# A change to a kernel

A Trainium2 kernel in Tile. Each change is traced through the code before it is run; then its result is given, and at the end why.

## The inputs

From the reference program:

~~~python
kernel_name = 'mk_conv_attn_hybrid_d4_conv_nchw256_e68af1'
~~~

The reference program's inputs, by name, type and shape:

~~~text
x: float32 [4, 256, 32, 32]
L0_conv_norm_g: float32 [256]
L0_conv_norm_b: float32 [256]
L0_conv_in_w: float32 [772, 256]
L0_conv_conv_w: float32 [512, 4]
L0_conv_conv_b: float32 [512]
L0_conv_dt_bias: float32 [4]
L0_conv_A_log: float32 [4]
L0_conv_Dp: float32 [4]
L0_conv_rms_w: float32 [256]
L0_conv_out_w: float32 [256, 256]
L0_conv_se1_w: float32 [64, 256]
L0_conv_se1_b: float32 [64]
L0_conv_se2_w: float32 [256, 64]
L0_conv_se2_b: float32 [256]
L1_conv_g_w: float32 [1, 256]
L1_conv_g_b: float32 [1]
L1_conv_theta_w: float32 [1, 256]
L1_conv_theta_b: float32 [1]
L1_conv_phi_w: float32 [1, 256]
L1_conv_phi_b: float32 [1]
L1_conv_w_w: float32 [256, 1]
L1_conv_w_b: float32 [256]
L1_conv_bn_gamma: float32 [256]
L1_conv_bn_beta: float32 [256]
L2_attn_Wq: float32 [256, 256]
L2_attn_bq: float32 [256]
L2_attn_Wk: float32 [256, 256]
L2_attn_bk: float32 [256]
L2_attn_Wv: float32 [256, 256]
L2_attn_bv: float32 [256]
L2_ffn_Wg: float32 [256, 8]
L2_ffn_bg: float32 [8]
L2_ffn_W1: float32 [8, 256, 1024]
L2_ffn_b1: float32 [8, 1024]
L2_ffn_W2: float32 [8, 1024, 256]
L2_ffn_b2: float32 [8, 256]
L3_attn_W_qk: float32 [2, 256, 256]
L3_attn_b_qk: float32 [2, 256]
L3_attn_W_v: float32 [256, 256]
L3_attn_b_v: float32 [256]
L3_attn_gamma: float32 [256]
L3_attn_beta: float32 [256]
L3_ffn_U_i: float32 [256, 256]
L3_ffn_V_i: float32 [256, 256]
L3_ffn_b_i: float32 [256]
L3_ffn_U_f: float32 [256, 256]
L3_ffn_V_f: float32 [256, 256]
L3_ffn_b_f: float32 [256]
L3_ffn_U_c: float32 [256, 256]
L3_ffn_V_c: float32 [256, 256]
L3_ffn_b_c: float32 [256]
L3_ffn_U_o: float32 [256, 256]
L3_ffn_V_o: float32 [256, 256]
L3_ffn_b_o: float32 [256]
~~~

## The kernel

This version passes the check below. Parts that the changes do not touch are left out, as marked.

~~~python
from contextlib import ExitStack
from types import SimpleNamespace
import concourse.bass as bass
import concourse.tile as tile
from concourse import mybir
from concourse._compat import with_exitstack
from concourse.masks import make_identity, make_lower_triangular, make_upper_triangular
F32 = mybir.dt.float32
BF16 = mybir.dt.bfloat16
I32 = mybir.dt.int32
AF = mybir.ActivationFunctionType
ALU = mybir.AluOpType
AX = mybir.AxisListType
PSUM = bass.MemoryType.PSUM
DRAM = bass.MemoryType.DRAM
P = 128
B = 4
L = 1024
T = B * L
D = 256
C = D // P
W = 512
NBLK = T // W
BPI = L // W
NT = T // P
TPI = L // P
TPB = W // P
EPS = 1e-5
NH = 4
HD = 64
NXBC = 4
DCONV = 4
NSE = 64
E = 8
# ... lines 35 to 38 left out
NE = NT - TPI
EARLY = (2 * NE * P - E * (TW - 1)) // TW
TILES = (2 * T + E * (P - 1)) // TW - EARLY
# ... lines 42 to 71 left out
def _setup(s):
# ... lines 73 to 75 left out
    rows = s.const.tile([P, NROW], F32, name="rows")
# ... lines 77 to 83 left out
    s.ident = s.const.tile([P, P], F32, name="ident")
    make_identity(nc, s.ident)
    s.upper = s.const.tile([P, P], F32, name="upper")
    make_upper_triangular(nc, s.upper, diag=True)
    s.lower = s.const.tile([P, P], F32, name="lower")
    make_lower_triangular(nc, s.lower, diag=False)
    s.ones = s.const.tile([P, P], F32, name="ones")
    nc.vector.memset(s.ones, 1.0)
# ... lines 92 to 94 left out
    s.power = s.const.tile([P, TPI], F32, name="power")
    nc.vector.memset(s.power, -0.5)
    s.xn = s.dram.tile([T + P, D + 2], F32, name="xn")
    s.xn_early = s.dram.tile([NE * P, D + 2], F32, name="xn_early")
    s.acc = s.dram.tile([T + P, D], F32, name="acc")
    zero = s.const.tile([P, D + 2], F32, name="zero")
    nc.gpsimd.memset(zero, 0.0)
    for v in (s.xn, s.acc):
# ... lines 103 to 115 left out
def _normalise(s, pool, dst, src, mv):
    _scaled(s, dst, src, mv, _rstd(s, pool, mv))
def _rstd(s, pool, mv):
    n = mv.shape[1]
    rstd = pool.tile([P, n], F32, name=f"rstd{n}", bufs=3)
    s.nc.gpsimd.tensor_scalar_add(rstd, mv[:, :, 1], EPS)
    s.nc.gpsimd.tensor_tensor(rstd, rstd, s.power[:, :n], ALU.pow)
    return rstd
def _scaled(s, dst, src, mv, rstd):
    for j in range(dst.shape[1]):
        s.nc.vector.tensor_scalar(
            dst[:, j, :], src[:, j, :], mv[:, j, 0:1], rstd[:, j : j + 1],
            ALU.subtract, ALU.mult,
        )
def _turn(s, p, src, k):
    for j in range(src.shape[1]):
        s.nc.tensor.transpose(p[:, j, :], src[:, j, bass.ts(k, P)], s.ident)
def _layer0_and_1(s):
    nc, tc = s.nc, s.tc
    off = DCONV - 1
    with ExitStack() as ctx:
        keep = ctx.enter_context(tc.tile_pool(name="l0_keep", bufs=1))
        w = keep.tile([P, C, NW["w_l0"]], F32, name="w_l0")
        nc.scalar.dma_start(w, s.d["w_l0"].rearrange("(k p) n -> p k n", p=P))
        se2 = keep.tile([NSE, D], F32, name="se2")
        nc.scalar.dma_start(se2, s.d["w_se2"])
        wide = keep.tile([P, 2, D], F32, name="wide")
# ... lines 143 to 145 left out
        v = SimpleNamespace(
            w_zdt=w[:, :, :ZDT], w_xbc=w[:, :, ZDT : ZDT + 512], w_out=w[:, :, 772:1028],
            w_se1=w[:, :, 1028:1092], se2=se2, se2_b=wide[:, 0, :], beta=wide[:, 1, :],
            out_t=keep.tile([P, C, D], F32, name="out_t"),
            w_in=keep.tile([P, C, NSE], F32, name="w_in"),
            three=keep.tile([P, C, 3], F32, name="three"),
            of_x=keep.tile([P, NT, C, 3], F32, name="of_x"),
            of_y=keep.tile([P, NT, 3], F32, name="of_y"),
            xbc=[keep.tile([P, NXBC, off + L], F32, name=f"xbc{b}") for b in range(B)],
# ... lines 155 to 160 stand in the diff
        with tc.tile_pool(name="conv", bufs=2, side="right") as conv, ExitStack() as body:
            _project(s, v, keep, conv)
            v.dt, v.decay, v.total, v.tail = v.decays
            s.w_l2 = _weights(s, "w_l2")
            tc.keep_in_program_order(s.w_load)
            pools = SimpleNamespace(
                scan=body.enter_context(tc.tile_pool(name="ssm", bufs=2)),
# ... lines 168 to 171 left out
            for b in range(B):
                for c in range(TPI):
                    _scan(s, v, pools, b, c)
                    _by_channel(s, v, pools, b, c)
                    if b == 0 and c % 2 == 0:
                        _convolve_last(s, v, pools, conv, c // 2)
                    if b == 0 and c == TPI - 1:
                        _out_weights(s, v, pools)
                    if b > 0 and c == 1:
                        held = _attention(s, v, pools, b - 1)
                    if b > 0 and c >= TPI // 2:
                        n = 1 if b == B - 1 else 2
                        for j in range(n * (c - TPI // 2), n * (c - TPI // 2 + 1)):
                            _out(s, v, pools, b - 1, j, held, "p_o")
            beside = [
                lambda j=j: _out(s, v, pools, B - 2, j, held, "ptr") for j in range(TPI // 2, TPI)
            ]
            last = _attention(s, v, pools, B - 1, beside)
            for j in range(TPI):
                _out(s, v, pools, B - 1, j, last, "ptr")
        _layer1(s, v)
def _project(s, v, keep, conv):
    nc, tc = s.nc, s.tc
    off = DCONV - 1
    with ExitStack() as ctx:
        one = ctx.enter_context(tc.tile_pool(name="proj_one", bufs=1))
        pool = ctx.enter_context(tc.tile_pool(name="proj", bufs=2))
        ps = ctx.enter_context(tc.tile_pool(name="proj_ps", bufs=3, space=PSUM))
        turner = one.tile([P, C, 3 + P], F32, name="turner")
        for k in range(C):
            nc.vector.tensor_copy(turner[:, k, 3:], s.ident)
# ... lines 203 to 207 left out
        def load(i):
            b, t0 = divmod(i * W, L)
# ... lines 210 to 212 left out
            for j in range(TPB):
# ... lines 214 to 219 left out
                nc.scalar.copy(s.rows[:, n, :].rearrange("p (k q) -> p k q", k=C), p[:, :, 3:])
                nc.vector.tensor_copy(v.of_x[:, n], p[:, :, :3])
            at = slice(i * TPB, (i + 1) * TPB)
# ... lines 223 to 227 left out
        def turn(i):
            u = pool.tile([P, C, W], F32, name="u")
            for k in range(C):
                p = ps.tile([P, W], F32, name="p_w", bufs=4)
                _turn(s, p.rearrange("p (j t) -> p j t", t=P), held[i], k)
                nc.scalar.activation(
                    u[:, k, :], p, AF.Identity,
                    bias=s.col["norm_b"][:, k : k + 1], scale=s.col["norm_g"][:, k : k + 1],
                )
            held[i] = u
        def project(i):
            u = held.pop(i)
            b, t0 = divmod(i * W, L)
            for j in range(TPB):
# ... lines 242 to 247 left out
                nc.scalar.activation(v.zs[b][:, n, :], p[:, :D], AF.Silu)
                nc.vector.tensor_add(v.dtr[:, b * TPI + n, :], p[:, D:], s.row["dt_bias"])
            for m in range(NXBC):
# ... lines 251 to 255 left out
                nc.scalar.copy(v.xbc[b][:, m, off + t0 : off + t0 + W], p)
        def convolve(b):
            for m in range(NXBC):
                acc = _convolution(
                    s, v, conv, b, m, slice(0, L), s.col["conv_w"], s.col["conv_b"]
                )
                nc.scalar.activation(v.xbc[b][:, m, off:], acc, AF.Silu)
        load(0)
        load(1)
        turn(0)
        for i in range(NBLK):
            if i + 2 < NBLK:
                load(i + 2)
            if i + 1 < NBLK:
                turn(i + 1)
            project(i)
            if i == NBLK - 1:
                v.decays = _decays(s, keep, pool, ps, v.dtr)
# ... lines 274 to 280 stand in the diff
                    nc.scalar.activation(v.xbc[B - 1][:, m, :W], acc, AF.Silu)
def _tokens(b, lo, hi):
    off = 0 if b == B - 1 and hi <= W else DCONV - 1
    return slice(off + lo, off + hi)
def _convolution(s, v, conv, b, m, at, w, bias):
    nc = s.nc
    x = v.xbc[b][:, m, :]
    acc = conv.tile([P, L], F32, name="acc")[:, : at.stop - at.start]
    tap = w[:, m * DCONV : (m + 1) * DCONV]
    def shifted(j):
        return x[:, at.start + j : at.stop + j]
    nc.scalar.activation(
        acc, shifted(DCONV - 1), AF.Identity, bias=bias[:, m : m + 1], scale=tap[:, DCONV - 1 :]
    )
    for j in range(DCONV - 1):
        nc.vector.scalar_tensor_tensor(
            acc, shifted(j), tap[:, j : j + 1], acc, ALU.mult, ALU.add
        )
    return acc
def _convolve_last(s, v, pools, conv, m):
    nc = s.nc
    if m == 0:
        v.half_w = pools.out.tile([P, NXBC * DCONV], F32, name="half_w", bufs=1)
# ... lines 304 to 311 stand in the diff
    nc, tc = s.nc, s.tc
    shape = [P, NT, NH]
    dt = keep.tile(shape, F32, name="dt")
    a = keep.tile(shape, F32, name="a")
    head = keep.tile(shape, F32, name="head")
    total = keep.tile(shape, F32, name="total")
    tail = keep.tile(shape, F32, name="tail")
    e = pool.tile(shape, F32, name="e", bufs=1)
    nc.vector.scalar_tensor_tensor(e, dtr, -1.0, dtr, ALU.mult, ALU.max)
    nc.scalar.activation(e, e, AF.Exp, scale=-1.0)
# ... lines 322 to 329 left out
    nc.vector.scalar_tensor_tensor(den, e1, -1.0, none, ALU.add, ALU.add)
# ... lines 331 to 333 left out
    nc.vector.scalar_tensor_tensor(dt, dtr, 0.0, num, ALU.max, ALU.add)
    na = pool.tile([P, NH], F32, name="na")
    tc.keep_in_program_order(nc.scalar.activation(na, s.row["A_log"], AF.Exp))
    nc.vector.scalar_tensor_tensor(a, dt, -1.0, _bc(na, 1, NT), ALU.mult, ALU.mult)
    flat = a.rearrange("p n h -> p (n h)")
    for mat, dst in ((s.upper, head), (s.ones, total), (s.lower, tail)):
        p = ps.tile([P, ZDT], F32, name="p_z", bufs=2)[:, : NT * NH]
        nc.tensor.matmul(p, mat, flat, start=True, stop=True)
        nc.scalar.activation(dst.rearrange("p n h -> p (n h)"), p, AF.Exp)
    nc.vector.tensor_mul(tail, tail, dt)
    return dt, (a, head), total, tail
def _scan(s, v, pools, b, c):
    nc, pool, ps = s.nc, pools.scan, pools.ps
    (a, head), xbc, zs = v.decay, v.xbc[b], v.zs[b]
    if c == 0:
# ... lines 349 to 359 stand in the diff
    gm = pool.tile([P, P], F32, name="gm")
    nc.vector.tensor_mul(gm, ptr[:, 3, :], s.upper)
    xh = xb[:, :2, :].rearrange("p c (h d) -> p (c h) d", d=HD)
    au = pool.tile([P, NH, P], F32, name="au")
    for h in range(NH):
        nc.scalar.mul(au[:, h, :], s.upper, a[:, n, h : h + 1])
    pd = ps.tile([P, NH, P], F32, name="pd", bufs=1)
# ... lines 367 to 372 left out
    py = ps.tile([P, NH, HD], F32, name="py", bufs=1)
# ... lines 374 to 386 left out
    if c < TPI - 1:
# ... lines 388 to 393 left out
    nc.vector.tensor_mul(zs[:, c, :], zs[:, c, :], y.rearrange("p h d -> p (h d)"))
    sq = pool.tile([P, D], F32, name="sq")
    nc.scalar.activation(sq, zs[:, c, :], AF.Square, accum_out=v.ss[:, n : n + 1])
def _out_weights(s, v, pools):
    nc, pool, ps = s.nc, pools.out, pools.ps
# ... lines 399 to 404 left out
    for m in range(C):
        p = ps.tile([P, W], F32, name="p_o")
        for k in range(C):
            nc.tensor.transpose(p[:, bass.ts(k, P)], v.w_out[:, k, bass.ts(m, P)], s.ident)
        nc.scalar.copy(v.out_t[:, m, :], p[:, :D])
    p = ps.tile([P, W], F32, name="p_o")
    for m in range(C):
        for k in range(C):
            nc.tensor.matmul(
                p[:, bass.ts(m, NSE)], v.out_t[:, k, bass.ts(m, P)], v.w_se1[:, k, :],
                start=k == 0, stop=k == C - 1,
# ... lines 416 to 433 stand in the diff
    def fill(product):
        if beside:
            with s.tc.issue_after(product.ins):
# ... lines 437 to 452 stand in the diff
            p, v.w_in[:, k, :], pooled[:, k : k + 1], start=k == 0, stop=k == C - 1
        )
    fill(mm)
    hdn = pool.tile([NSE, P], F32, name="hdn")
    nc.scalar.activation(
        hdn, p.to_broadcast([NSE, P]), AF.Relu, bias=s.col["se1_b"][:NSE], scale=1.0 / L
    )
    p = small(P, D + C)
    nc.tensor.matmul(p[:, :D], hdn, v.se2, start=True, stop=True)
    for k in range(C):
        mm = nc.tensor.matmul(
            p[:, D + k : D + k + 1], v.se2[:, bass.ts(k, P)], hdn[:, :1], start=True, stop=True
        )
    fill(mm)
    fill(mm)
# ... lines 468 to 470 left out
    nc.scalar.activation(att, att, AF.Tanh, scale=0.5)
    nc.vector.tensor_scalar(att, att, 0.5, 0.5, ALU.mult, ALU.add)
    mine = pool.tile([P, C, 3], F32, name="mine")
    nc.vector.tensor_mul(mine, v.three, _bc(att[:, D:], 2, 3))
    p = small(P, C * 3)
    for m in range(C):
        for k in range(C):
            mm = nc.tensor.matmul(
                p[:, 3 * m : 3 * (m + 1)], v.out_t[:, k, bass.ts(m, P)], mine[:, k, :],
                start=k == 0, stop=k == C - 1,
            )
    fill(mm)
    w = pool.tile([P, C, D + 3], F32, name="w_att")
    nc.vector.tensor_mul(w[:, :, :D], v.w_out, _bc(att[:, :D], 1, C))
    nc.scalar.copy(w[:, :, D:], p.rearrange("p (m i) -> p m i", i=3))
    return w
# ... lines 487 to 503 stand in the diff
    s.m_qk = s.const.tile([P, C, D], F32, name="m_qk")
    s.b_qk = s.const.tile([P, C], F32, name="b_qk")
    def matrix(m):
        p = ps.tile([P, D], F32, name=f"p_q{m}")
        for k in range(C):
            nc.tensor.matmul(
                p, wq[:, k, bass.ts(m, P)], wk[:, k, :], start=k == 0, stop=k == C - 1
            )
        nc.scalar.copy(s.m_qk[:, m, :], p)
    def bias():
        p = ps.tile([P, C], F32, name="p_b")
        for m in range(C):
            for k in range(C):
                nc.tensor.matmul(
                    p[:, m : m + 1], wk[:, k, bass.ts(m, P)], s.col["bq"][:, k : k + 1],
# ... lines 519 to 525 stand in the diff
        pool = ctx.enter_context(tc.tile_pool(name="l1", bufs=1))
# ... lines 527 to 537 stand in the diff
        all3 = new("all3", NT, 3)
        nc.vector.tensor_add(all3, v.of_x[:, :, 0, :], v.of_x[:, :, 1, :])
        nc.vector.tensor_add(all3, all3, v.of_y)
        g = new("g", NT)
        nc.vector.tensor_scalar(g, all3[:, :, 2], s.row["g_b"], 1.0 / L, ALU.add, ALU.mult)
        prod = new("prod", NT)
        nc.vector.scalar_tensor_tensor(
            prod, all3[:, :, 1], s.row["phi_b"], g, ALU.add, ALU.mult
        )
        dot = new("dot", B)
        nc.vector.tensor_reduce(dot, prod.rearrange("p (b n) -> p b n", b=B), AX.X, ALU.add)
# ... lines 549 to 551 left out
        nc.vector.scalar_tensor_tensor(
            y.rearrange("p (b n) -> p b n", b=B),
            all3[:, :, 0].rearrange("p (b n) -> p b n", b=B), s.row["theta_b"],
            _bc(dots, 2, TPI), ALU.add, ALU.mult,
# ... lines 556 to 562 left out
        part = new("part", 1)
        nc.vector.tensor_reduce(part, y, AX.X, ALU.add)
        mean = total("sum", part)
# ... lines 566 to 568 left out
        nc.vector.scalar_tensor_tensor(square, y, 1.0, y, ALU.mult, ALU.mult, accum_out=part2)
        var = total("sum2", part2)
        scale = new("scale", C)
        nc.vector.tensor_scalar(scale, w2, var, EPS, ALU.mult, ALU.add)
        nc.gpsimd.tensor_tensor(scale, scale, s.power[:, :C], ALU.pow)
        nc.gpsimd.tensor_mul(scale, scale, wg)
        p = ps.tile([P, D], F32, name="p_row")
# ... lines 576 to 582 stand in the diff
    nc, tc = s.nc, s.tc
    wv, w_gate, m_qk, b_qk = s.w_l2[:, :, 2 * D : 3 * D], s.w_l2[:, :, 768:776], s.m_qk, s.b_qk
    scale = D**-0.5
    own = s.choice = ExitStack()
    mine = own.enter_context(tc.tile_pool(name="choice", bufs=2))
    one = own.enter_context(tc.tile_pool(name="choice_ps", bufs=1, space=PSUM))
    with ExitStack() as ctx:
        pool = ctx.enter_context(tc.tile_pool(name="l2", bufs=2))
        ps = ctx.enter_context(tc.tile_pool(name="l2_ps", bufs=2, space=PSUM))
# ... lines 592 to 597 left out
        def front(b):
            v = SimpleNamespace(
                u=pool.tile([P, C, L], F32, name="u"), q=pool.tile([P, C, L], F32, name="q"),
                v=pool.tile([P, TPI, D], F32, name="v"),
            )
            un = {}
            def norm(i, parts=1):
                n = b * TPI + i * TPB
                un[i] = pool.tile([P, TPB, D], F32, name="un")
                for lo in range(0, TPB, TPB // parts):
                    at = slice(lo, lo + TPB // parts)
                    mine = s.rows[:, n + at.start : n + at.stop, :]
                    for j in range(TPB // parts):
                        m = n + lo + j
                        nc.vector.scalar_tensor_tensor(
                            mine[:, j, :], s.l1_row, s.l1_y[:, m : m + 1], mine[:, j, :],
                            ALU.mult, ALU.add,
# ... lines 615 to 617 left out
            def turn(i):
                for k in range(C):
                    p = wide()
                    _turn(s, p.rearrange("p (j t) -> p j t", t=P), un[i], k)
                    dst = v.u[:, k, bass.ts(i, W)]
                    if k % 2:
                        nc.vector.tensor_copy(dst, p)
                    else:
                        nc.scalar.copy(dst, p)
            def query(i):
                for m in range(C):
# ... lines 629 to 634 left out
                    nc.scalar.activation(
                        v.q[:, m, bass.ts(i, W)], p, AF.Identity, bias=b_qk[:, m : m + 1]
# ... lines 637 to 651 left out
        def give(first, last, pool=mine, wide=wide):
# ... lines 653 to 658 left out
            def moments(lo, hi):
                mine = s.rows[:, lo:hi, :]
                nc.sync.dma_start(s.acc[lo * P : hi * P, :].rearrange("(j p) d -> p j d", p=P), mine)
                mv = _moments(s, pool, lambda j: mine[:, j, :], hi - lo)
                held[lo] = mv, _rstd(s, pool, mv)
            def scaled(lo, hi):
                _scaled(s, xn[:, lo - first : hi - first, :D], s.rows[:, lo:hi, :], *held[lo])
            def norm(lo, hi):
                moments(lo, hi)
                scaled(lo, hi)
            def turn(lo, hi):
                for k in range(C):
                    p = wide()[:, : (hi - lo) * P]
                    _turn(
                        s, p.rearrange("p (j t) -> p j t", t=P),
                        xn[:, lo - first : hi - first, :D], k,
                    )
                    nc.scalar.copy(xnT[:, k, (lo - first) * P : (hi - first) * P], p)
            def logits(lo, hi):
                at = slice(lo - first, hi - first)
                p = slim()[:, : TPB * E].rearrange("p (j e) -> p j e", e=E)
                for j in range(lo - first, hi - first):
# ... lines 681 to 685 left out
                nc.vector.tensor_add(lg[:, at, :], p[:, at, :], _bc(s.row["bg"], 1, hi - lo))
# ... lines 687 to 701 left out
        def scores(g):
            b, j = divmod(g, TPI)
            v = images[b]
            p = ps.tile([P, BPI, W], F32, name="p_s")
            for h in range(BPI):
# ... lines 707 to 712 left out
            nc.vector.tensor_reduce(top, p, AX.XY, ALU.max)
            nc.vector.tensor_scalar_mul(top, top, -scale)
            pr = pool.tile([P, L], F32, name="pr")
            total = pool.tile([P, 1], F32, name="total", bufs=4)
            nc.scalar.activation(
                pr, p.rearrange("p h w -> p (h w)"), AF.Exp, bias=top, scale=scale,
                accum_out=total,
# ... lines 720 to 722 left out
        def turned(pr):
            prT = pool.tile([P, TPI, P], F32, name="prT")
            for h in range(BPI):
                p = wide()
                for m in range(TPB):
                    nc.tensor.transpose(
                        p[:, bass.ts(m, P)], pr[:, bass.ts(h * TPB + m, P)], s.ident
                    )
                dst = prT[:, h * TPB : (h + 1) * TPB, :].rearrange("p n t -> p (n t)")
                if h % 2:
                    nc.scalar.copy(dst, p)
                else:
                    nc.vector.tensor_copy(dst, p)
            return prT
        def product(g, prT, total):
            p = slim()
            for n in range(TPI):
                nc.tensor.matmul(
                    p, prT[:, n, :], images[g // TPI].v[:, n, :], start=n == 0, stop=n == TPI - 1
                )
            nc.vector.scalar_tensor_tensor(
                s.rows[:, g, :], p, total, s.rows[:, g, :], ALU.mult, ALU.add
# ... lines 745 to 749 left out
        now, before = scores(0), None
        aside, given = [], []
        for g in range(NT):
            b, j = divmod(g, TPI)
# ... lines 754 to 757 left out
            if aside:
                for f in aside.pop(0):
# ... lines 760 to 764 left out
            for _ in range(3 if g > NE else 1):
                if given:
                    given.pop(0)()
# ... lines 768 to 783 left out
def _layer2_experts(s, beside):
    nc, tc, v = s.nc, s.tc, s.plan
    with ExitStack() as ctx:
        pool = ctx.enter_context(tc.tile_pool(name="moe", bufs=2))
        ps = ctx.enter_context(tc.tile_pool(name="moe_ps", bufs=2, space=PSUM))
        s.fetch.pools.append(pool)
# ... lines 790 to 798 left out
        rest = nc.values_load(v.rest[0:1, 0:1], min_val=0, max_val=TILES)
# ... lines 800 to 845 left out
def _of_picks(s, pool, name, values, n):
    nc, v = s.nc, s.plan
    small = pool.tile([P, E], BF16, name=f"{name}_e")
# ... lines 849 to 994 left out
def _plan_constants(s, pool):
# ... lines 996 to 1000 left out
    v.before = pool.tile([P, NT + 1, E], F32, name="before")
# ... lines 1002 to 1007 left out
    v.rest = pool.tile([P, 1], I32, name="rest")
# ... lines 1009 to 1054 left out
    f.weights, f.rows, f.at = weights, rows, at
# ... lines 1056 to 1063 left out
def _expert_tiles(s, pool, ps, tiles, aside=None):
# ... lines 1065 to 1077 left out
    for i, (tab, number) in enumerate(tiles):
# ... lines 1079 to 1092 left out
        for m in range(NHC):
# ... lines 1094 to 1098 left out
            nc.scalar.activation(hT[:, m, :], ph, AF.Gelu, bias=b1[:, m : m + 1])
        if i + 1 < len(tiles):
            xT = turn(f.got[0])
        for j, n in enumerate(places):
# ... lines 1103 to 1108 left out
            tc.keep_in_program_order(
                nc.vector.scalar_tensor_tensor(
                    gate[:, :2], mine[j][:, D:], 1.0, tab.second[:, n, :], ALU.mult, ALU.mult,
                    accum_out=gate[:, 2:],
# ... lines 1113 to 1117 left out
            nc.gpsimd.indirect_dma_start(
                out=s.acc, out_offset=f.at(tab.rows, n), in_=y, in_offset=None,
                compute_op=ALU.add,
            )
def _layer3_attention(s):
# ... lines 1123 to 1125 left out
    with ExitStack() as ctx:
        u, a, lam, b_q = s.u, s.a, s.lam, s.b_q
        keep = ctx.enter_context(tc.tile_pool(name="l3_keep", bufs=1))
        wqT = keep.tile([P, C, D], F32, name="w_q")
        nc.scalar.dma_start(wqT, s.d["w_q"].rearrange("(k p) n -> p k n", p=P))
        bn = keep.tile([P, C, B, nc.vector.BN_STATS_DIM], F32, name="bn_stats")
        for k in range(C):
            nc.gpsimd.tensor_scalar_mul(b_q[:, k, :], s.ones, s.col["b_q"][:, k : k + 1])
        with ExitStack() as body:
            pool = body.enter_context(tc.tile_pool(name="l3", bufs=2))
            ps = body.enter_context(tc.tile_pool(name="l3_ps", bufs=2, space=PSUM))
            def front(b):
                un = pool.tile([P, TPI, D], F32, name="un")
                mine = s.rows[:, b * TPI : (b + 1) * TPI, :]
                for i in range(BPI):
                    at = slice(i * TPB, (i + 1) * TPB)
# ... lines 1142 to 1145 left out
                    for k in range(C):
                        p = ps.tile([P, W], F32, name="p_w")
                        _turn(s, p.rearrange("p (j t) -> p j t", t=P), un[:, at, :], k)
                        dst = u[:, k, b * L + i * W : b * L + (i + 1) * W]
                        if k % 2:
                            nc.vector.tensor_copy(dst, p)
                        else:
                            nc.scalar.copy(dst, p)
                key = pool.tile([P, C, L], F32, name="key")
                total = pool.tile([P, C], F32, name="total")
                for m in range(C):
                    p = ps.tile([P, BPI, W], F32, name="p_k")
                    for i in range(BPI):
                        for k in range(C):
                            nc.tensor.matmul(
                                p[:, i, :], wk[:, k, bass.ts(m, P)],
                                u[:, k, b * L + i * W : b * L + (i + 1) * W],
# ... lines 1163 to 1165 left out
                    nc.vector.tensor_reduce(top, p, AX.XY, ALU.max, negate=True)
                    nc.scalar.activation(
                        key[:, m, :], p.rearrange("p i w -> p (i w)"), AF.Exp, bias=top,
                        accum_out=total[:, m : m + 1],
# ... lines 1170 to 1172 left out
            def back(b, un, key, total):
                kt = pool.tile([P, TPI, D], F32, name="kt")
                for n in range(0, TPI, 2):
                    p = ps.tile([P, W], F32, name="p_w")
                    for i in range(2):
                        for m in range(C):
                            nc.tensor.transpose(
                                p[:, bass.ts(2 * i + m, P)], key[:, m, bass.ts(n + i, P)], s.ident
                            )
                    dst = kt[:, n : n + 2, :].rearrange("p n d -> p (n d)")
                    if n % 4:
                        nc.vector.tensor_copy(dst, p)
                    else:
                        nc.scalar.copy(dst, p)
                ut = pool.tile([P, C, D], F32, name="ut")
                for m in range(C):
                    p = ps.tile([P, D], F32, name="p_d")
                    for n in range(TPI):
                        nc.tensor.matmul(
                            p, un[:, n, bass.ts(m, P)], kt[:, n, :],
                            start=n == 0, stop=n == TPI - 1,
                        )
                    nc.scalar.copy(ut[:, m, :], p)
                for m in range(C):
# ... lines 1197 to 1201 left out
                    nc.vector.scalar_tensor_tensor(
                        lam[:, m, b, :], p, total[:, m : m + 1], s.row["b_v"], ALU.mult, ALU.add
# ... lines 1204 to 1206 left out
            for _ in range(4):
                nc.tensor.matmul(p[:, :D], s.ident, s.rows[:, 0, :], start=True, stop=True)
# ... lines 1209 to 1214 left out
        ps = ctx.enter_context(tc.tile_pool(name="l3_bn_ps", bufs=2, space=PSUM))
        with tc.manual_schedule(engines=IN_ORDER):
            _layer3_first(s, pool, ps, bn, wq, wqT)
def _layer3_first(s, pool, ps, bn, wq, wqT):
# ... lines 1219 to 1221 left out
    p_q = [ps.tile([P, W], F32, name="p_w") for _ in range(C)]
# ... lines 1223 to 1229 left out
    nc.scalar.activation(
        q[:, 0].rearrange("p b t -> p (b t)"), p_q[0], AF.Identity, bias=s.col["b_q"][:, 0:1]
# ... lines 1232 to 1235 left out
    scale = pool.tile([P, C], F32, name="bn_scale", bufs=1)
    nc.gpsimd.tensor_scalar_add(scale, mv[:, :, 1], EPS)
    nc.gpsimd.tensor_tensor(scale, scale, s.power[:, :C], ALU.pow)
    nc.gpsimd.tensor_mul(scale, scale, s.col["gamma"])
    def matrices(b, ms):
        def mm(p):
# ... lines 1242 to 1247 left out
        def out(p):
            nc.scalar.copy(
# ... lines 1250 to 1252 left out
        return mm, out
    def bias(b):
        def mm(p):
            for k in range(C):
                nc.tensor.matmul(
                    p[:, :D], b_q[:, k, :], lam[:, k, b, :], start=k == 0, stop=k == C - 1
                )
        def out(p):
            nc.scalar.copy(s.bias[:, b, :], p[:, :D])
        return mm, out
    mine = s.rows.rearrange("p (b i) d -> p i b d", b=B)[:, 0]
    p_u = [ps.tile([P, 2, D], F32, name="p_u") for _ in range(B // 2)]
# ... lines 1265 to 1267 left out
    between = [matrices(b, [m]) for b in range(B) for m in range(C)]
    def other():
        mm, out = between.pop(0)
        p = ps.tile([P, D], F32, name="p_d")
        mm(p)
        out(p)
    def scaled(b):
        for m in range(C):
            v = lam[:, m, b, :]
            nc.vector.tensor_scalar(
                v, v, mv[:, m, 0:1], scale[:, m : m + 1], ALU.subtract, ALU.mult
            )
            nc.scalar.activation(v, v, AF.Identity, bias=s.col["beta"][:, m : m + 1])
# ... lines 1281 to 1285 left out
    def normalised(first, last):
        at = slice(first, last)
        _normalise(s, pool, un[:, at, :], mine[:, at, :], moments[:, at, :])
    def turned(first, last):
        for k in range(C):
            for b in range(first, last):
                nc.tensor.transpose(p_t[k][:, bass.ts(b, P)], un[:, b, bass.ts(k, P)], s.ident)
# ... lines 1293 to 1301 left out
                p_u[b // 2][:, b % 2, :], q[:, k, b, :], lam[:, k, b, :],
                start=k == 0, stop=k == C - 1,
            )
    added(0)
    added(1)
    rstd = _rstd(s, pool, moments[:, : B // 2, :])
    added(2)
# ... lines 1309 to 1321 stand in the diff
        if k % 2:
# ... lines 1323 to 1329 stand in the diff
    for n, w in (("w_u", s.w_u), ("w_v", s.w_v)):
        nc.scalar.dma_start(w, s.d[n].rearrange("(k p) n -> p k n", p=P))
    for v in (s.w_u, s.w_v, s.row["b_lstm"].unsqueeze(1)):
        io = v.rearrange("p k (j g q) -> p (k j) g q", j=NJ, g=NG)[:, :, 1:, :]
        s.tc.keep_in_program_order(nc.vector.tensor_scalar_mul(io, io, 0.5))
    nc.vector.tensor_scalar_mul(s.w_v, s.w_v, 0.5)
    Q = NG * C * 32
    s.gate_bias = pool.tile([P, Q], F32, name="gate_bias")
    for j in range(NJ):
        at = slice(32 * j, 32 * (j + 1))
        nc.scalar.copy(s.gate_bias[at, :], s.row["b_lstm"][at, j * Q : (j + 1) * Q])
    s.top = pool.tile([P, P], F32, name="top_row")
    nc.vector.tensor_copy(s.top, s.ident[:, 0:1].to_broadcast([P, P]))
    s.pick = pool.tile([P, SG, NJ, 32], F32, name="pick")
    nc.gpsimd.memset(s.pick, 0.0)
    for t in range(SG):
        nc.vector.tensor_copy(
            s.pick[:, t, :, :B],
            s.ident.rearrange("p (j b t) -> p j b t", j=NJ, t=SG)[:, :, :, t],
        )
def _layer3_lstm(s):
    nc, tc = s.nc, s.tc
    w_u, w_v, bias, pick = s.w_u, s.w_v, s.gate_bias, s.pick
    S = C * B
    Q = NG * C * 32
    with ExitStack() as ctx:
        hp = ctx.enter_context(tc.tile_pool(name="lstm_h", bufs=1))
        pool = ctx.enter_context(tc.tile_pool(name="lstm", bufs=3))
        ps = ctx.enter_context(tc.tile_pool(name="lstm_ps", bufs=1, space=PSUM))
        hs = hp.tile([P, L, S], F32, name="hs")
        hv = hs.rearrange("p l (c b) -> p l c b", b=B)
        parts = [slice(g * C * 32, (g + 1) * C * 32) for g in range(NG)]
# ... lines 1362 to 1373 left out
        def applied(i):
# ... lines 1375 to 1377 left out
            for b in range(B):
                n = b * TPI + i
                v = SimpleNamespace()
                def product(h, k, b=b, n=n, v=v):
# ... lines 1382 to 1385 left out
                    nc.tensor.matmul(
                        v.p[:, bass.ts(h, P)], s.u[:, k, bass.ts(n, P)] if k < C else s.top,
                        s.a[:, k, b, bass.ts(h, P)] if k < C else s.bias[:, b, bass.ts(h, P)],
                        start=k == 0, stop=k == C,
                    )
                def add(h, n=n, v=v):
# ... lines 1392 to 1395 left out
                def moments(v=v):
                    nc.vector.bn_aggr(v.mv, v.stats.rearrange("p h d -> p (h d)"))
                    v.rstd = pool.tile([P, 1], F32, name="rstd")
                    nc.gpsimd.tensor_scalar_add(v.rstd, v.mv[:, 1:2], EPS)
                    nc.gpsimd.tensor_tensor(v.rstd, v.rstd, s.power[:, :1], ALU.pow)
                    nc.gpsimd.tensor_mul(v.mv[:, 0:1], v.mv[:, 0:1], v.rstd)
                    nc.gpsimd.tensor_scalar_mul(v.mv[:, 0:1], v.mv[:, 0:1], -1.0)
                def norm(n=n, v=v):
                    v.un = pool.tile([P, D], F32, name="un")
                    nc.scalar.activation(
                        v.un, s.rows[:, n, :], AF.Identity, bias=v.mv[:, 0:1], scale=v.rstd
                    )
                def turn(k, v=v):
                    v.t = aside()[:, :P]
                    nc.tensor.transpose(v.t, v.un[:, bass.ts(k, P)], s.ident)
                def out(k, b=b, v=v):
                    nc.scalar.copy(
# ... lines 1413 to 1416 left out
                steps += [(None, None, f(g, h)) for g in (add, stats) for h in range(2)]
# ... lines 1418 to 1421 left out
        def inputs(i, now=False):
            xg[i] = pool.tile([P, Q], F32, name="xg", bufs=4)
            p = aside()[:, :Q]
            def mm(k):
# ... lines 1426 to 1431 left out
            def out():
                nc.scalar.copy(xg[i], p)
                nc.gpsimd.tensor_add(xg[i], xg[i], bias)
            if now:
                for k in range(C):
                    mm(k)
                nc.vector.tensor_add(xg[i], p, bias)
            return mm, out
        def residual(i):
            held = {}
            part = pool.tile([P, C, B, P], F32, name="part", bufs=2)
            def mm(c, b):
                held[c, b] = aside()[:, :P]
                nc.tensor.transpose(
                    held[c, b], s.rows[:, b * TPI + i, bass.ts(c, P)], s.ident
                )
            def out(c, b):
                nc.scalar.copy(part[:, c, b, :], held[c, b])
            def store(c, b, last):
                dst, h = part[:, c, b, :], hv[:, bass.ts(i, P), c, b]
                if last:
                    nc.vector.scalar_tensor_tensor(dst, h, 0.5, dst, ALU.mult, ALU.add)
                else:
                    half = pool.tile([P, P], F32, name="half")
                    nc.gpsimd.tensor_scalar_mul(half, h, 0.5)
                    nc.gpsimd.tensor_add(dst, dst, half)
                nc.sync.dma_start(s.out[b, c * P : (c + 1) * P, bass.ts(i, P)], part[:, c, b, :])
            return mm, out, store
# ... lines 1460 to 1471 left out
        def begun():
            held = {}
            def first():
                held["mm"], held["out"] = inputs(1)
                held["mm"](0)
            steps = [(first, None, None), (lambda: held["mm"](1), lambda: held["out"](), None)]
            for mm, out in s.rest:
                def product(mm=mm, out=out):
                    held["p"] = aside()
                    mm(held["p"])
# ... lines 1482 to 1484 left out
        for t in range(L):
            i, r = divmod(t, SG)
            if t % P == 0:
                mm_x, out_x, store_x = residual(t // P)
                ahead = applied(t // P + 1) if t // P + 1 < TPI else []
                if t == 0:
                    ahead = begun() + ahead
            mm = out = late = None
            if t == 0:
                pass
            elif i + 2 < L // SG and r in (1, 2):
                if r == 1:
                    mm_g, out_g = inputs(i + 2)
                mm = lambda: mm_g(r - 1)
                out = out_g if r == 2 else None
            elif t % 16 == 5:
                c, b = divmod(t % P // 16, B)
                mm, out = lambda: mm_x(c, b), lambda: out_x(c, b)
            elif ahead:
                mm, out, late = ahead.pop(0)
# ... lines 1505 to 1514 left out
            if t + 1 < L:
                inject(t + 1)
            if mm:
                mm()
# ... lines 1519 to 1532 left out
            nc.vector.tensor_tensor_scan(
                scan, z[:, 0 : 3 * S], z[:, 26 : 26 + 3 * S], 0.0, ALU.mult, ALU.add
# ... lines 1535 to 1559 left out
def conv_attn_hybrid_kernel(ctx: ExitStack, tc: tile.TileContext, d: dict, out: bass.AP):
    s = SimpleNamespace(tc=tc, nc=tc.nc, d=d, out=out)
    s.const = ctx.enter_context(tc.tile_pool(name="const", bufs=1))
    s.dram = ctx.enter_context(tc.tile_pool(name="dram", bufs=1, space=DRAM))
    rows = ExitStack()
    pool = rows.enter_context(tc.tile_pool(name="rows", bufs=1, side="right"))
    s.rows = pool.tile([P, NT, D], F32, name="rows")
# ... lines 1567 to 1569 left out
    with tc.tile_pool(name="plan", bufs=1) as plan, tc.tile_pool(name="moe_in", bufs=1) as first:
# ... lines 1571 to 1578 left out
    pool = ctx.enter_context(tc.tile_pool(name="rows", bufs=1))
    s.rows = pool.tile([P, NT, D], F32, name="rows")
# ... lines 1581 to 1586 left out
    with tc.tile_pool(name="l3_u", bufs=1) as pool:
        s.u = pool.tile([P, C, T], F32, name="u")
        s.a = pool.tile([P, C, B, D], F32, name="a")
        s.bias = pool.tile([P, B, D], F32, name="bias")
# ... lines 1591 to 1622 left out
    rows = {
        **{k: l0[k] for k in ("dt_bias", "A_log", "Dp")},
        **{k: l1[k] for k in ("g_b", "theta_b", "phi_b")},
        "bv": l2["bv"], "bg": moe["bg"], "b_v": l3["b_v"],
        "b_lstm": gates("b")[0],
    }
# ... lines 1629 to 1671 left out
~~~

## The check

Each version is built for the chip and then run in the instruction-level simulator with its race detector on. The run must end, and the outputs must be finite and agree with the reference within bounds. A version can fail by a data race, a semaphore race, a deadlock, NaN or inf, wrong values, a read of memory that it has not written, or a refusal by the build. The simulator fills memory that was never written with NaN and refuses most reads of bytes that still belong to an earlier tile. Tile gives a tile its slot at its first write; tiles of one tag take their slots in the order in which the code first writes them, while other ready work may be reordered; a deadlock over slots is found when the kernel is built.

## Change 1, to the kernel above

~~~diff
--- before.py
+++ after.py
@@ -155,6 +155,7 @@
             zs=[keep.tile([P, TPI, D], F32, name=f"zs{b}") for b in range(B)],
             dtr=keep.tile([P, NT, NH], F32, name="dtr"),
             ss=keep.tile([P, NT], F32, name="ss"),
+            part=keep.tile([P, B, C, TPI], F32, name="part"),
         )
         for x in v.xbc:
             nc.gpsimd.memset(x[:, :, :off], 0.0)
@@ -274,7 +275,7 @@
             if i % BPI == BPI - 1 and i + 1 < NBLK:
                 convolve(i // BPI)
             if i == NBLK - BPI:
-                for m in range(NXBC):
+                for m in range(C):
                     acc = _convolution(
                         s, v, conv, B - 1, m, slice(0, W), s.col["conv_w"], s.col["conv_b"]
                     )
@@ -304,8 +305,9 @@
         v.half_b = pools.out.tile([P, NXBC], F32, name="half_b", bufs=1)
         nc.gpsimd.tensor_scalar_mul(v.half_w, s.col["conv_w"], 0.5)
         nc.gpsimd.tensor_scalar_mul(v.half_b, s.col["conv_b"], 0.5)
-    acc = _convolution(s, v, conv, B - 1, m, slice(W, L), v.half_w, v.half_b)
-    dst = v.xbc[B - 1][:, m, _tokens(B - 1, W, L)]
+    lo = W if m < C else 0
+    acc = _convolution(s, v, conv, B - 1, m, slice(lo, L), v.half_w, v.half_b)
+    dst = v.xbc[B - 1][:, m, DCONV - 1 + lo :]
     nc.scalar.activation(dst, acc, AF.Tanh)
     nc.vector.scalar_tensor_tensor(dst, dst, 1.0, acc, ALU.add, ALU.mult)
 def _decays(s, keep, pool, ps, dtr):
@@ -349,11 +351,12 @@
         v.state = pool.tile([P, NH, HD], F32, name="state")
     state = v.state
     n = b * TPI + c
-    t = _tokens(b, c * P, (c + 1) * P)
+    t = slice(DCONV - 1 + c * P, DCONV - 1 + (c + 1) * P)
+    t_x = _tokens(b, c * P, (c + 1) * P)
     bT, cT = xbc[:, 2, t], xbc[:, 3, t]
     ptr = ps.tile([P, 4, P], F32, name="ptr")
     for m in range(3):
-        nc.tensor.transpose(ptr[:, m, :], xbc[:, m, t], s.ident)
+        nc.tensor.transpose(ptr[:, m, :], xbc[:, m, t_x if m < C else t], s.ident)
     nc.tensor.matmul(ptr[:, 3, :], bT, cT, start=True, stop=True)
     xb = pool.tile([P, 3, P], F32, name="xb")
     nc.scalar.copy(xb, ptr[:, :3, :])
@@ -416,18 +419,23 @@
             )
     nc.scalar.copy(v.w_in.rearrange("p m n -> p (m n)"), p[:, : C * NSE])
 def _by_channel(s, v, pools, b, c):
-    nc = s.nc
+    nc, pool = s.nc, pools.out
+    n = b * TPI + c
+    rstd = v.ss[:, n : n + 1]
+    nc.gpsimd.tensor_scalar(rstd, rstd, 1.0 / D, EPS, ALU.mult, ALU.add)
+    nc.gpsimd.tensor_tensor(rstd, rstd, s.power[:, :1], ALU.pow)
+    diag = pool.tile([P, P], F32, name="diag")
+    nc.vector.tensor_scalar_mul(diag, s.ident, rstd)
     p = pools.ps.tile([P, W], F32, name="p_o")[:, :D]
     for k in range(C):
-        nc.tensor.transpose(p[:, bass.ts(k, P)], v.zs[b][:, c, bass.ts(k, P)], s.ident)
-    nc.scalar.copy(
-        v.xbc[b][:, :C, _tokens(b, c * P, (c + 1) * P)], p.rearrange("p (k t) -> p k t", k=C)
-    )
-    if c >= TPI - 2:
-        n = slice(b * TPI, (b + 1) * TPI - 1) if c == TPI - 2 else slice(b * TPI + c, b * TPI + c + 1)
-        rstd = v.ss[:, n]
-        nc.gpsimd.tensor_scalar(rstd, rstd, 1.0 / D, EPS, ALU.mult, ALU.add)
-        nc.gpsimd.tensor_tensor(rstd, rstd, s.power[:, : n.stop - n.start], ALU.pow)
+        nc.tensor.matmul(
+            p[:, bass.ts(k, P)], v.zs[b][:, c, bass.ts(k, P)], diag, start=True, stop=True
+        )
+    for k in range(C):
+        nc.scalar.activation(
+            v.xbc[b][:, k, _tokens(b, c * P, (c + 1) * P)], p[:, bass.ts(k, P)], AF.Identity,
+            accum_out=v.part[:, b, k, c : c + 1],
+        )
 def _attention(s, v, pools, b, beside=()):
     nc, pool, ps = s.nc, pools.out, pools.ps
     beside = list(beside)
@@ -437,16 +445,8 @@
                 beside.pop(0)()
     def small(*shape):
         return ps.tile([P, W], F32, name="p_o")[: shape[0], : shape[1]]
-    p = small(P, C)
-    for k in range(C):
-        for c in range(TPI):
-            n = b * TPI + c
-            nc.tensor.matmul(
-                p[:, k : k + 1], v.zs[b][:, c, bass.ts(k, P)], v.ss[:, n : n + 1],
-                start=c == 0, stop=c == TPI - 1,
-            )
     pooled = pool.tile([P, C], F32, name="pooled")
-    nc.vector.tensor_copy(pooled, p)
+    nc.vector.tensor_reduce(pooled, v.part[:, b], AX.X, ALU.add)
     p = small(NSE, 1)
     for k in range(C):
         mm = nc.tensor.matmul(
@@ -487,17 +487,14 @@
 def _out(s, v, pools, b, j, w, tag):
     nc = s.nc
     n = b * TPI + j
-    rstd = v.ss[:, n : n + 1]
     p = pools.ps.tile([P, W], F32, name="p_y", tag=tag)[:, : D + 3]
     for k in range(C):
         nc.tensor.matmul(
             p, v.xbc[b][:, k, _tokens(b, j * P, (j + 1) * P)], w[:, k, :],
             start=k == 0, stop=k == C - 1,
         )
-    nc.vector.scalar_tensor_tensor(
-        s.rows[:, n, :], p[:, :D], rstd, s.rows[:, n, :], ALU.mult, ALU.add
-    )
-    nc.scalar.activation(v.of_y[:, n, :], p[:, D:], AF.Copy, scale=rstd)
+    nc.vector.tensor_add(s.rows[:, n, :], s.rows[:, n, :], p[:, :D])
+    nc.scalar.copy(v.of_y[:, n, :], p[:, D:])
 def _query_weights(s, ps):
     nc = s.nc
     wq, wk = (s.w_l2[:, :, j * D : (j + 1) * D] for j in range(2))
@@ -519,7 +516,7 @@
                     start=k == 0, stop=k == C - 1,
                 )
         nc.scalar.copy(s.b_qk, p)
-    return [lambda: matrix(0), lambda: matrix(1), bias]
+    return [[lambda: matrix(0)], [], [lambda: matrix(1)]], bias
 def _layer1(s, v):
     nc, tc = s.nc, s.tc
     with ExitStack() as ctx:
@@ -527,11 +524,12 @@
         ps = ctx.enter_context(tc.tile_pool(name="l1_ps", bufs=1, space=PSUM))
         def new(name, *shape):
             return pool.tile([P, *shape], F32, name=name)
-        beside = _query_weights(s, ps)
+        beside, bias = _query_weights(s, ps)
         def summed(dst, values):
             mm = nc.tensor.matmul(dst, s.ones, values, start=True, stop=True)
             with tc.issue_after(mm.ins):
-                beside.pop(0)()
+                for f in beside.pop(0):
+                    f()
         w2, wg = new("w2", C), new("wg", C)
         nc.gpsimd.tensor_mul(w2, s.col["w_w"], s.col["w_w"])
         nc.gpsimd.tensor_mul(wg, s.col["w_w"], s.col["bn_gamma"])
@@ -576,7 +574,9 @@
         for k in range(C):
             diag = new(f"diag{k}", P)
             nc.vector.tensor_scalar_mul(diag, s.ident, scale[:, k : k + 1])
-            nc.tensor.matmul(p[:, bass.ts(k, P)], s.ones, diag, start=True, stop=True)
+            mm = nc.tensor.matmul(p[:, bass.ts(k, P)], s.ones, diag, start=True, stop=True)
+        with tc.issue_after(mm.ins):
+            bias()
         s.l1_row = s.const.tile([P, D], F32, name="l1_row")
         nc.vector.tensor_copy(s.l1_row, p)
 def _layer2_attention(s):
@@ -1309,13 +1309,14 @@
     _scaled(s, un[:, : B // 2, :], mine[:, : B // 2, :], moments[:, : B // 2, :], rstd)
     added(3)
     normalised(B // 2, B)
-    for _ in range(5):
-        other()
+    other()
+    other()
     p_t += [ps.tile([P, W], F32, name="p_w") for _ in range(C)]
     turned(0, B // 2)
     for _ in range(3):
         other()
     turned(B // 2, B)
+    other()
     for k in range(C):
         dst = s.u3_first[:, k, :].rearrange("p (g b t) -> p b g t", b=B, t=SG)
         src = p_t[k].rearrange("p (b g t) -> p b g t", b=B, t=SG)
@@ -1323,7 +1324,7 @@
             nc.vector.tensor_copy(dst, src)
         else:
             nc.scalar.copy(dst, src)
-    s.rest = [bias(b) for b in range(B)]
+    s.rest = between + [bias(b) for b in range(B)]
 def _lstm_constants(s, pool):
     nc = s.nc
     s.w_u, s.w_v = (pool.tile([P, C, NW[n]], F32, name=n) for n in ("w_u", "w_v"))
~~~

### Trace

1. The hunks in order.
 - `part`, [P, 4, 2, 8] fp32 (256 bytes), joins `keep`.
 - The early half convolution of image 3 covers m = 0, 1 only.
 - `_convolve_last` uses `lo = 0` for m = 2, 3.
 - `_scan` splits `t` from `t_x`.
 - `_by_channel` computes rstd per chunk, builds `diag`, multiplies into the `p_o` tile, and evacuates with `accum_out`.
 - `_attention` reduces `v.part`, and one `p_o` tile goes.
 - `_out` drops the rstd scaling.
 - `_query_weights` returns three lists and `bias`, which now follows the `p_row` matmuls.
 - `_layer3_first` calls `other()` six times and puts the leftover of `between` in `s.rest`, for the LSTM.

2. Image 3 layout. At i = 6, m = 0 and 1 read columns 0..514 and write 0..511. Columns 512..514 keep raw tokens 509..511, which the second half needs. For m = 2, `slice(0, 1024)` reads columns 0..1026. Columns 0..2 are zero by `nc.gpsimd.memset(x[:, :, :off], 0.0)`, and the rest is raw. `dst` is columns 3..1026, length 1024, equal to `acc`. For m = 0, `dst` is 515..1026, length 512. `_convolve_last` runs at b = 0, c = 0, 2, 4, 6, before image 3 is scanned. The form (tanh(a) + 1)·a with halved weights is silu. No gap.

3. `_scan` indices. For b = 3, c = 3: `t_x` is 384..511 for channels 0, 1, and `t` is 387..514 for B and C. For c = 4, both are 515..642. These match step 2. Lines 374 to 386 are left out, so a further use of `t` there cannot be checked.

4. Is the `diag` product the right one? out[ch, t] = Σ zs[tok, ch]·diag[tok, t] = zs[t, ch]·rstd[t]. The two `start=True` matmuls use disjoint 128-column ranges, 1 KiB of one bank, and neither accumulates later. The Trainium skill's PSUM page says `first_mm` clears bits, not data, so the first product survives the second clear. GpSimd touches only `v.ss` and `s.power`, both SBUF. `ss[:, n]` is written by the Square activation of the same chunk before `_by_channel`.

5. Pooling. `accum_out=v.part[:, b, k, c : c + 1]` fills c = 0..7 for both k. `_attention(b - 1)` comes at c = 1 of the next image, and for b = 3 after the loop, so all 16 columns exist. The reduction over X turns [P, 2, 8] into [P, 2]. The sum over tokens of zs·rstd is what the removed matmuls gave.

6. `_out`. `xbc` now holds normalised values, so `tensor_add` with one PSUM input is legal and correct. `of_y` likewise needs no scale. The tile accesses are ordered by Tile. The missing `small(P, C)` leaves one fewer rotation of `p_o` and no consumer without a producer.

7. Layer 1. The three printed or implied reductions pop [matrix 0], [], [matrix 1]. The earlier list also had three entries. `bias()` then writes `p_b`, its own tag, and `s.b_qk` before layer 2 reads it. `issue_after(mm.ins)` names an earlier PE matmul, so no backward edge arises.

8. Layer 3, count. `between` has 4·2 = 8 entries. The old code popped 5 + 3 = 8. The new one pops 2 + 3 + 1 = 6, leaving `matrices(3, [0])` and `matrices(3, [1])`. They run in `begun()`, whose steps precede `applied(1)` in `ahead = begun() + ahead`, so `s.a` for b = 3 is traced before its use. The count and the consumer order hold.

9. Which operands does a deferred `matrices` closure read? Its body is left out (lines 1242 to 1247). The result is a[in, d] = Σ_e Wq[in, e]·lam[e, d], and `applied` uses `s.a` against `s.u` with the input channel on partitions. The stationary operand must therefore have e on partitions. The key projection takes natural weights as `wk[:, k, bass.ts(m, P)]`, and the query projection needs its weights in the same form. The argument `wqT` may be what is left for `matrices`.

10. Where does `wqT` live? `keep = ctx.enter_context(tc.tile_pool(name="l3_keep", bufs=1))` and `wqT = keep.tile([P, C, D], F32, name="w_q")`, inside the `with ExitStack() as ctx` of `_layer3_attention`. That stack closes when the function returns, right after `_layer3_first`. The old deferred closures, `bias(b)`, read `b_q` and `lam`, taken from `s.b_q` and `s.lam`, which outlive the function. `wqT` has no such owner, and the diff does not move it.

11. What follows? `_layer3_lstm` opens `lstm_h` with `hs`, 1024·8·4 = 32768 bytes, and the `lstm` pool. Their space comes from what layer 3's closed pools gave back, `w_q`'s 2048 bytes probably among it; the exact placement is in left-out lines. A tile's release depends on every accessor of it, and one accessor may now be the deferred matmul, at about t = 2 or 3. A new tile over those bytes cannot be written before that release. The recurrence writes `hs` at t = 0, and the PE matmuls of t = 1 need it; in the PE stream the deferred matmul stands behind them. So `hs` would wait on the release of `w_q`, the release on the deferred matmul, and that matmul on PE work that needs `hs`. This would be a cycle over memory, found in the build. If release happens at the pool's close instead, the same matmul would read bytes given to another tile.

12. Other places. `diag` adds 512 bytes per buffer and `part` 256; the full total cannot be formed. The deferred product takes an `aside()` tile; the closure's width is unseen, but `bias(b)` slices `[:, :D]` from the same tile, so D columns fit.

13. Weighing. Layers 0 to 2 close by steps 2 to 7. The suspected fault is a deferred read of `wqT` after `l3_keep` closes. The likeliest first symptom is the cycle between the slot of a new LSTM tile and the late reader, and a read of reassigned bytes ranks second. The left-out body of `matrices` and the placement of the pools leave some doubt.

Verdict before the run: it deadlocks (chance of passing: 22 in 100).

### Result

The version passed the check. It also gave the right result on a Trainium2 chip.

## Why change 1 passed

A near version read memory that it had not written, or went out of bounds:

~~~text
RuntimeError: Attempt to read data for sbuf tensor part_1540 (id: 231) accessed memory that's potentially conflicting with
  - u_822 (line 229, id: 113)
~~~

From that version to this one (the hunks that bear on the fault; 3 others are left out):

~~~diff
--- before.py
+++ after.py
@@ -156,4 +156,5 @@
             dtr=keep.tile([P, NT, NH], F32, name="dtr"),
             ss=keep.tile([P, NT], F32, name="ss"),
+            part=keep.tile([P, B, C, TPI], F32, name="part"),
         )
         for x in v.xbc:
@@ -417,6 +421,4 @@
 def _by_channel(s, v, pools, b, c):
     nc, pool = s.nc, pools.out
-    if c == 0:
-        v.part = pool.tile([P, C, TPI], F32, name="part")
     n = b * TPI + c
     rstd = v.ss[:, n : n + 1]
@@ -433,5 +435,5 @@
         nc.scalar.activation(
             v.xbc[b][:, k, _tokens(b, c * P, (c + 1) * P)], p[:, bass.ts(k, P)], AF.Identity,
-            accum_out=v.part[:, k, c : c + 1],
+            accum_out=v.part[:, b, k, c : c + 1],
         )
 def _attention(s, v, pools, b, beside=()):
@@ -445,5 +447,5 @@
         return ps.tile([P, W], F32, name="p_o")[: shape[0], : shape[1]]
     pooled = pool.tile([P, C], F32, name="pooled")
-    nc.vector.tensor_reduce(pooled, v.part, AX.X, ALU.add)
+    nc.vector.tensor_reduce(pooled, v.part[:, b], AX.X, ALU.add)
     p = small(NSE, 1)
     for k in range(C):
~~~

The easiest place to break is the pooled sum. The loop calls `_attention(s, v, pools, b - 1)` at `c == 1` of image b, after `_by_channel` has run for c = 0 and 1 of that image. So the partial sums of image b - 1 must survive the start of image b. Here `part` is one `keep` tile of shape [P, B, C, TPI]. `accum_out=v.part[:, b, k, c : c + 1]` writes each image's own 8 columns per k, and `v.part[:, b]` inside `_attention` reads the finished image.

The near version made a new tile at `if c == 0:` and rebound `v.part`. `_attention` for image b - 1 then reduced image b's tile, in which only columns 0 and 1 of 8 were written. The message fits: the read of `part_1540` met bytes of the earlier tile `u_822`. That the first such read was at b = 1 is likely; the message names no image. The rule, that most reads of bytes still belonging to an earlier tile are refused, comes from the check's text and the message. The rebinding comes from the code.

In layer 3, eight matrix closures become six calls plus two in `s.rest`, traced before `applied(1)`. The run shows this legal, but the printed lines do not show where those operands lie.

The trace in hindsight. Step 11 went wrong. It built a cycle on "`w_q`'s 2048 bytes probably among it", an overlap between `w_q` and `hs` that no printed line establishes. Step 9 had only inferred that the deferred closure reads `wqT`. So a suspicion was ranked as the likeliest outcome.

Its timing is also false. "At about t = 2 or 3" contradicts the loop: t = 1 and t = 2 take the `r in (1, 2)` branch, so `ahead` is first popped at t = 3, and `begun()` puts two input steps before the entries of `s.rest`. Those two go at t = 3 and t = 4, and t = 5 takes the `t % 16 == 5` branch, so the first deferred matrix comes at t = 6 or later.

Step 5 did close the real risk, naming `_attention(b - 1)` at c = 1 and the 16 filled columns, but step 13 gave it no weight as the riskiest new access. The trace's named fault did not stop this version in the simulator or on the chip.

To carry over. When a consumer runs one image late, check that the per-image buffer it reads is still reached under that image's index or handle after the next image has begun. A deadlock over reused space needs a shown overlap and a shown late reader, not probable ones.
